# A change to a kernel

A Trainium2 kernel in Tile for eight cores. Each change is traced through the code before it is run; then its result is given, and at the end why.

## The inputs

From the reference program:

~~~python
kernel_name = 'mk_xattn_seq_d1_seqx_r2_5455ae'
~~~

The reference program's inputs, by name, type and shape, before any split over the cores:

~~~text
x: bfloat16 [32, 512, 512]
ctx_1024: bfloat16 [32, 77, 512]
L0_xattn_Wq: bfloat16 [512, 1024]
L0_xattn_bq: bfloat16 [1024]
L0_xattn_Wk: bfloat16 [512, 1024]
L0_xattn_bk: bfloat16 [1024]
L0_xattn_Wv: bfloat16 [512, 1024]
L0_xattn_bv: bfloat16 [1024]
L0_xattn_Wo: bfloat16 [1024, 512]
L0_xattn_bo: bfloat16 [512]
L0_xattn_ln_gamma: bfloat16 [512]
L0_xattn_ln_beta: bfloat16 [512]
~~~

## The kernel

This version passes the check below.

~~~python
from concourse import bass, mybir
from concourse.libnrt import (
    CoreAddress,
    get_dma_mask_from_physical,
    logical_to_physical_core_id,
)
from concourse.kernels.custom_comms.mesh import tile_mesh_allgather_device
from concourse.masks import make_identity
F32 = mybir.dt.float32
BF16 = mybir.dt.bfloat16
AF = mybir.ActivationFunctionType
ALU = mybir.AluOpType
AX = mybir.AxisListType
ET = mybir.EngineType
NC = 8
NB = 4
S = 512
D = 512
T = 77
H = 16
DH = 64
HD = H * DH
KT = D // 128
EPS = 1e-5
N_ARMS = 512
P_LIMIT = 2.0**56
R_LIMIT = 2.0**39
TINY = 2.0**-62
P_ = "L0_xattn_"
def input_shard_spec():
    ax = ("core_a", "core_b", "hbm")
    return {"x": (ax, None, None), "ctx_1024": (ax, None, None)}
def kernel(tc, ins, outs):
    nc = tc.nc
    out = outs[0]
    x, ctx = ins["x"], ins["ctx_1024"]
    Wq, Wk, Wv, Wo = (ins[P_ + n] for n in ("Wq", "Wk", "Wv", "Wo"))
    bq, bk, bv, bo = (ins[P_ + n] for n in ("bq", "bk", "bv", "bo"))
    gam, bet = ins[P_ + "ln_gamma"], ins[P_ + "ln_beta"]
    from contextlib import ExitStack
    with ExitStack() as es:
        cst = es.enter_context(tc.tile_pool(name="cst", bufs=1))
        landp = es.enter_context(tc.tile_pool(name="land", bufs=1))
        drp = es.enter_context(tc.tile_pool(name="landd", bufs=1, space=bass.MemoryType.DRAM))
        nc.scalar.preload_act_table_set("natural_log_exp_and_others")
        CN = NB * T
        x_sb = [cst.tile([128, 4, D], BF16, name=f"x{b}") for b in range(NB)]
        ctx_sb = cst.tile([128, 3, D], BF16, name="ctx_sb")
        wq_sb = [cst.tile([128, KT, 512], BF16, name=f"wq{i}") for i in range(2)]
        wk_sb = [cst.tile([128, KT, 512], BF16, name=f"wk{i}") for i in range(2)]
        wv_sb = [cst.tile([128, KT, 512], BF16, name=f"wv{i}") for i in range(2)]
        wo_sb = cst.tile([128, 8, D], BF16, name="wo")
        brow = cst.tile([24, 128], BF16, name="brow")
        grow = cst.tile([8, 128], BF16, name="grow")
        bvb = cst.tile([128, HD], BF16, name="bvb")
        bob = cst.tile([128, D], BF16, name="bob")
        cflat = ctx[:, :, :].rearrange("b t d -> (b t) d")
        def xload(b):
            nc.sync.dma_start(out=x_sb[b][:], in_=x[b].rearrange("(p j) d -> p j d", j=4))
        def wload(dst, src, i):
            nc.sync.dma_start(
                out=dst[i][:], in_=src[:, i * 512 : (i + 1) * 512].rearrange("(k p) n -> p k n", p=128)
            )
        def wqload(h):
            src = Wq[:, h * 512 : (h + 1) * 512].rearrange("(i k p) n -> i p k n", i=4, k=KT)
            for i in range(4):
                nc.sync.dma_start(out=wq_sb[h][32 * i : 32 * i + 32], in_=src[i])
        for i in (0, 2, 1):
            r1 = min(CN, (i + 1) * 128)
            nc.sync.dma_start(out=ctx_sb[: r1 - i * 128, i, :], in_=cflat[i * 128 : r1, :])
        for h in range(2):
            nc.sync.dma_start(
                out=x_sb[0][:, 2 * h : 2 * h + 2, :],
                in_=x[0].rearrange("(p j) d -> p j d", j=4)[:, 2 * h : 2 * h + 2, :],
            )
        nc.sync.dma_start(out=grow[0:4, :], in_=gam[:].rearrange("(k p) -> k p", p=128))
        nc.sync.dma_start(out=grow[4:8, :], in_=bet[:].rearrange("(k p) -> k p", p=128))
        wload(wk_sb, Wk, 0)
        nc.sync.dma_start(out=brow[8:16, :], in_=bk[:].rearrange("(k p) -> k p", p=128))
        nc.sync.dma_start(out=brow[0:8, :], in_=bq[:].rearrange("(k p) -> k p", p=128))
        for r, vec in ((16, gam), (20, bet)):
            nc.sync.dma_start(
                out=brow[r : r + 4, :].rearrange("k (i p) -> k i p", i=4),
                in_=vec[:].rearrange("(i k p) -> k i p", i=4, k=KT),
            )
        wload(wv_sb, Wv, 0)
        wqload(0)
        nc.sync.dma_start(out=bvb[:], in_=bv[:].partition_broadcast(128))
        wload(wk_sb, Wk, 1)
        xload(1)
        wqload(1)
        wload(wv_sb, Wv, 1)
        nc.sync.dma_start(out=bob[:], in_=bo[:].partition_broadcast(128))
        wo_v = Wo[:, :].rearrange("(g j f i) n -> f j i g n", g=4, j=4, f=2, i=32)
        wo_d = wo_sb[:].rearrange("p (g f) n -> f p g n", f=2)
        for j in range(4):
            for f in range(2):
                nc.sync.dma_start(out=wo_d[f, 32 * j : 32 * j + 32], in_=wo_v[f, j])
        xload(2)
        xload(3)
        wrm = cst.tile([128, 512], BF16, name="wrm")
        nc.vector.memset(wrm[:], 0.5)
        ident = cst.tile([128, 128], BF16, name="ident")
        make_identity(nc, ident[:])
        ones = cst.tile([128, 32], BF16, name="ones")
        nc.gpsimd.memset(ones[:], 1.0)
        vecf = cst.tile([128, 32], F32, name="vecf")
        epst = cst.tile([128, 1], F32, name="epst")
        nc.gpsimd.memset(epst[:], EPS)
        accP = cst.tile([128, NB * 8], F32, name="accP")
        accR = cst.tile([128, NB * 4 + 1], F32, name="accR")
        nc.gpsimd.memset(accP[:], 0.0)
        tiny = cst.tile([128, 1], F32, name="tiny")
        nc.gpsimd.memset(tiny[:], TINY)
        NF = NB * 12 + 1
        ok = cst.tile([128, NF], BF16, name="ok")
        okr = cst.tile([1, NF], BF16, name="okr")
        ok_all = cst.tile([1, NC, NF], BF16, name="ok_all")
        cnt = cst.tile([1, 2], F32, name="cnt")
        flag = cst.tile([1, 1], mybir.dt.int32, name="flag")
        mvc = cst.tile([128, 3, 2], F32, name="mvc")
        nc.gpsimd.memset(mvc[:], 1.0)
        kT = [cst.tile([128, CN], BF16, name=f"kT{m}") for m in range(8)]
        xcT = cst.tile([128, KT, 384], BF16, name="xcT")
        nc.gpsimd.memset(xcT[:, :, CN:], 0.0)
        vflat = [cst.tile([min(128, CN - i * 128), HD], BF16, name=f"vf{i}") for i in range(3)]
        v_sb = [vflat[0]] + [cst.tile([T, HD], BF16, name=f"v{b}") for b in range(1, NB)]
        chunks = [(b, 2 * h, 2, 0, D) for b in range(2) for h in range(2)]
        chunks += [(2, j, 1, 0, D) for j in range(4)] + [(3, 0, 1, 0, D)]
        chunks += [(3, j, 1, c, D // 2) for j in (1, 2, 3) for c in (0, D // 2)]
        K_LOC = 8
        land = []
        for k, (b, j0, nj, c0, ncol) in enumerate(chunks):
            if b < 2:
                land.append(drp.tile([7, 128, nj * ncol], BF16, name=f"land{k}"))
            else:
                land.append(landp.tile([128, NC, nj * ncol], BF16, name=f"land{k}"))
        def slot(k, i):
            return land[k][i, :, :] if chunks[k][0] < 2 else land[k][:, i + 1, :]
        wkp = es.enter_context(tc.tile_pool(name="work", bufs=2))
        pmm = es.enter_context(tc.tile_pool(name="pmm", bufs=2, space=bass.MemoryType.PSUM))
        pss = es.enter_context(tc.tile_pool(name="pss", bufs=2, space=bass.MemoryType.PSUM))
        pav = es.enter_context(tc.tile_pool(name="pav", bufs=1, space=bass.MemoryType.PSUM))
        es2 = es.enter_context(ExitStack())
        cc = es2.enter_context(
            tc.collective(
                replica_groups=[list(range(NC))],
                shared_outs=[t[:] for t in land] + [ok_all[:]],
                sems=len(chunks) + 3,
            )
        )
        res = {}
        def send(k, src):
            b, j0, nj, c0, ncol = chunks[k]
            js, cs = slice(j0, j0 + nj), slice(c0, c0 + ncol)
            for arm in tc.SwitchCoreId([ET.Pool, ET.SP], n=N_ARMS):
                rank = arm.logical % NC
                base = arm.logical - rank
                node = arm.node_id_4
                r0 = logical_to_physical_core_id(base, node)
                if rank == 0:
                    if k == 0:
                        cc.wait_entry_barrier(synchronizes=[])
                    inc = 0
                    for r in range(1, NC):
                        inc += get_dma_mask_from_physical(logical_to_physical_core_id(base + r, node), r0).bit_count()
                    if b < 2:
                        nc.sync.dma_start(out=out[b].rearrange("(p j) d -> p j d", j=4)[:, js, cs], in_=src)
                    cc.wait_inc(cc.sems[k], inc, acquire=[land[k][:]])
                    dst = out[:, :, :].rearrange("(c b) (p j) d -> b p c j d", c=NC, j=4)
                    if b < 2:
                        for c in range(1, NC):
                            nc.sync.dma_start(
                                out=dst[b, :, c, js, cs], in_=slot(k, c - 1).rearrange("p (j d) -> p j d", d=ncol)
                            )
                    else:
                        nc.sync.dma_start(
                            out=dst[b, :, :, js, cs].rearrange("p c j d -> p c (j d)"), in_=land[k][:]
                        )
                else:
                    to = CoreAddress.from_physical(r0)
                    mask = get_dma_mask_from_physical(arm.pa.phys, r0)
                    cc.remote_dma(
                        slot(k, rank - 1),
                        src.rearrange("p j d -> p (j d)"),
                        remote_sem=cc.sems[k],
                        pid=to.pnc,
                        routing_id=to.rid,
                        dma_engine_mask=mask,
                        local_sem=cc.sems[len(chunks) + 1] if k >= K_LOC else None,
                    )
                    if k == len(chunks) - 1:
                        cc.wait_inc(
                            cc.sems[len(chunks) + 1],
                            (len(chunks) - K_LOC) * mask.bit_count(),
                            acquire_for_writing=[res[i][:] for i in range(K_LOC, len(chunks))],
                            block_collective=True,
                        )
        es2.enter_context(tc.manual_schedule(engines={ET.PE, ET.Activation, ET.DVE}))
        NU = 4 * NB
        lnst = {}
        XB = 2
        xn4_t = cst.tile([128, 4, D], BF16, name="xn4")
        xn4 = {f"x{b}": xn4_t for b in range(XB, NB)}
        def ln_stats(key, i, ap, n, nt=4, aggr=True):
            if key not in lnst:
                st = wkp.tile([128, nt, 6], F32, name=f"st_{key}", tag="st")
                mv = mvc if key == "c" else wkp.tile([128, nt, 2], F32, name=f"mv_{key}", tag="mv")
                rs = wkp.tile([128, nt], F32, name=f"rs_{key}", tag="rs")
                lnst[key] = (st, mv, rs, {})
            st, mv, rs, _ = lnst[key]
            nc.vector.bn_stats(st[:n, i, :], ap)
            if aggr:
                nc.vector.bn_aggr(mv[:n, i, :], st[:n, i, :])
        def ln_rstd(key):
            st, mv, rs, _ = lnst[key]
            nc.scalar.activation(rs[:], mv[:, :, 1], AF.Ln, bias=epst[:])
            nc.scalar.activation(rs[:], rs[:], AF.Exp, scale=-0.5)
        def ln_norm(key, i, ap, n, eng=None):
            st, mv, rs, xns = lnst[key]
            if key in xn4:
                xn4_i = xn4[key][:, i, :]
                nc.vector.tensor_scalar(
                    xn4_i, ap, mv[:n, i, 0:1], rs[:n, i : i + 1], ALU.subtract, ALU.mult
                )
                return
            xn = wkp.tile([128, D], BF16, name=f"xn_{key}{i}", tag="xn", bufs=8)
            dst = xn[:n, :]
            if key != "c":
                dst = dst.rearrange("t (k i p) -> t k i p", k=KT, i=4)
                ap = ap.rearrange("t (i k p) -> t k i p", i=4, k=KT)
            (eng or nc.vector).tensor_scalar(dst, ap, mv[:n, i, 0:1], rs[:n, i : i + 1], ALU.subtract, ALU.mult)
            xns[i] = (xn, n)
        def act_stats(key, i, ap, n):
            mv = lnst[key][1]
            nm = wkp.tile([128, 1], F32, name=f"nm_{key}{i}", tag="nm")
            junk = wkp.tile([128, D], BF16, name=f"ju_{key}{i}", tag="ju", bufs=1)
            nc.scalar.activation(junk[:n], ap, AF.Identity, scale=-(D**-1.5), accum_out=nm[:n])
            nc.scalar.activation(junk[:n], ap, AF.Square, bias=nm[:n], scale=D**-0.5, accum_out=mv[:n, i, 1:2])
            nc.gpsimd.tensor_scalar(mv[:n, i, 0:1], nm[:n], -(D**0.5), None, ALU.mult)
        def x_stats(b, j):
            ln_stats(f"x{b}", j, x_sb[b][:, j, :], 128)
        def x_norm(b, j, eng=None):
            ln_norm(f"x{b}", j, x_sb[b][:, j, :], 128, eng)
            if b < XB:
                x_bias(b, j)
        def x_bias(b, j):
            nc.gpsimd.tensor_tensor(x_sb[b][:, j, :], x_sb[b][:, j, :], bob[:], ALU.add)
        def transp(xns, dst, ks, name, pool, tag, eng):
            v0 = 24 if dst is xcT else 16
            pt = pool.tile([128, len(ks), 512], BF16, name=f"pt_{name}{ks[0]}", tag=tag)
            for i, k in enumerate(ks):
                off = 0
                for _, (xn, n) in sorted(xns.items()):
                    nc.tensor.transpose(pt[:, i, off : off + n], xn[:n, k * 128 : (k + 1) * 128], ident[:n, :n])
                    off += n
            for i, k in enumerate(ks):
                g_, b_ = vecf[:, v0 + k : v0 + k + 1], vecf[:, v0 + 4 + k : v0 + 5 + k]
                if eng == "act":
                    nc.scalar.activation(dst[:, k, :off], pt[:, i, :off], AF.Identity, bias=b_, scale=g_)
                else:
                    nc.vector.tensor_scalar(dst[:, k, :off], pt[:, i, :off], g_, b_, ALU.mult, ALU.add)
        xsT, qT, pT, oT = {}, {}, {}, {}
        xa, xd = {}, {}
        def xb_write(b, j0, j1):
            if j0 == 0:
                xd[b] = drp.tile([S, D], BF16, name=f"xd{b}")
            (nc.sync if b == 2 else nc.gpsimd).dma_start(
                out=xd[b][:, :].rearrange("(p j) d -> p j d", j=4)[:, j0:j1, :], in_=xn4[f"x{b}"][:, j0:j1, :]
            )
        def xb_read(b):
            xa[b] = wkp.tile([128, 16, 128], BF16, name=f"xa{b}", tag="xa", bufs=1)
            xsT[b] = wkp.tile([128, KT, S], BF16, name=f"xsT{b}", tag="xsT")
            src = xd[b][:, :].rearrange("(m t j) d -> t j m d", m=4, j=4)
            for i in range(4):
                (nc.sync if b == 2 else nc.gpsimd).dma_start(
                    out=xa[b][32 * i : 32 * i + 32].rearrange("t (j m) c -> t j m c", j=4),
                    in_=src[:, :, :, 128 * i : 128 * i + 128],
                )
        def xb_transp(b, k, h):
            nc.vector.transpose(
                xsT[b][:, k, 256 * h : 256 * h + 256].rearrange("p (s t) -> p s t", t=32),
                xa[b][:, 8 * h : 8 * h + 8, 32 * k : 32 * k + 32],
            )
        def xb_affine(b, k, eng):
            g_, b_ = vecf[:, 16 + k : 17 + k], vecf[:, 20 + k : 21 + k]
            if eng == "act":
                nc.scalar.activation(xsT[b][:, k, :], xsT[b][:, k, :], AF.Identity, bias=b_, scale=g_)
            else:
                nc.vector.tensor_scalar(xsT[b][:, k, :], xsT[b][:, k, :], g_, b_, ALU.mult, ALU.add)
        def xT(b, ks, eng, pool=pav, tag=None):
            if ks[0] == 0:
                xsT[b] = wkp.tile([128, KT, S], BF16, name=f"xsT{b}", tag="xsT")
            transp(lnst[f"x{b}"][3], xsT[b], ks, f"x{b}", pool, tag or f"o{ks[0] // 2}", eng)
        def bank(name, where):
            pool = {"mm": pmm, "s": pss}.get(where, pav)
            return pool.tile([128, 512], F32, name=name, tag=where)
        def kproj(m, eng="dve", where="mm"):
            ps = bank(f"kps{m}", where)
            w = wk_sb[m // 4]
            for k in range(KT):
                nc.tensor.matmul(
                    ps[:, :CN],
                    w[:, k, (m % 4) * 128 : (m % 4 + 1) * 128],
                    xcT[:, k, :CN],
                    start=k == 0,
                    stop=k == KT - 1,
                )
            bias = vecf[:, 8 + m : 9 + m]
            if eng == "act":
                nc.scalar.activation(kT[m][:], ps[:, :CN], AF.Identity, bias=bias)
            else:
                nc.vector.tensor_scalar(kT[m][:], ps[:, :CN], bias, None, ALU.add)
        def vproj(i, n, where="mm"):
            r0, r1 = i * 128, min(CN, (i + 1) * 128)
            cs = slice(n * 512, (n + 1) * 512)
            ps = bank(f"vps{i}{n}", where)
            for k in range(KT):
                nc.tensor.matmul(
                    ps[:], xcT[:, k, r0 : r0 + 128], wv_sb[n][:, k, :], start=k == 0, stop=k == KT - 1
                )
            def finish():
                nc.vector.tensor_tensor(vflat[i][:, cs], ps[: r1 - r0, :], bvb[: r1 - r0, cs], ALU.add)
                for b in range(1, NB):
                    lo, hi = max(r0, b * T), min(r1, (b + 1) * T)
                    if lo < hi:
                        dst = v_sb[b][lo - b * T : hi - b * T, cs]
                        nc.sync.dma_start(out=dst, in_=vflat[i][lo - r0 : hi - r0, cs])
            return finish
        def unit(u):
            b, g = divmod(u, 4)
            if b < NB - 1:
                return b, 0, S, [[2 * g], [2 * g + 1]]
            return b, 128 * g, 128, [[0, 1, 2, 3], [4, 5, 6, 7]]
        def qproj(u, q2, where="mm"):
            b, t0, nt, prs = unit(u)
            ps = bank(f"qps{u}{q2}", where)
            qT[u, q2] = wkp.tile([128, S], BF16, name=f"qT{u}{q2}", tag="qT", bufs=4)
            for i, p in enumerate(prs[q2]):
                w = wq_sb[p // 4]
                c = slice(i * nt, (i + 1) * nt)
                for k in range(KT):
                    nc.tensor.matmul(
                        ps[:, c],
                        w[:, k, (p % 4) * 128 : (p % 4 + 1) * 128],
                        xsT[b][:, k, t0 : t0 + nt],
                        start=k == 0,
                        stop=k == KT - 1,
                    )
            n, p0 = len(prs[q2]), prs[q2][0]
            if n == 1:
                bias = vecf[:, p0 : p0 + 1]
                if q2 and u % 4:
                    nc.scalar.activation(qT[u, q2][:], ps[:], AF.Identity, bias=bias)
                else:
                    nc.vector.tensor_scalar(qT[u, q2][:], ps[:], bias, None, ALU.add)
            else:
                nc.vector.tensor_tensor(
                    qT[u, q2][:].rearrange("p (i t) -> p i t", i=n),
                    ps[:].rearrange("p (i t) -> p i t", i=n),
                    vecf[:, p0 : p0 + n].unsqueeze(2).to_broadcast([128, n, nt]),
                    ALU.add,
                )
        def scores(u):
            b, t0, nt, prs = unit(u)
            pT[u] = wkp.tile([T, 4, S], BF16, name=f"pT{u}", tag="pT", bufs=2)
            for q2 in range(2):
                sp = pss.tile([T, 2, S], F32, name=f"s{u}{q2}", tag="s")
                for i, p in enumerate(prs[q2]):
                    c = slice(i * nt, (i + 1) * nt)
                    for a in range(2):
                        nc.tensor.matmul(
                            sp[:, a, c],
                            kT[p][64 * a : 64 * a + 64, b * T : (b + 1) * T],
                            qT[u, q2][64 * a : 64 * a + 64, c],
                            start=True,
                            stop=True,
                        )
                n = 2 * u + q2
                nc.scalar.activation(
                    pT[u][:, 2 * q2 : 2 * q2 + 2, :], sp[:], AF.Exp, scale=0.125, accum_out=accP[:T, n : n + 1]
                )
        def head_cols(u):
            b, t0, nt, prs = unit(u)
            heads = []
            for q2 in range(2):
                for i, p in enumerate(prs[q2]):
                    for a in range(2):
                        heads.append((2 * p + a, pT[u][:, 2 * q2 + a, i * nt : (i + 1) * nt]))
            g0 = min(h for h, _ in heads) // 4
            return [(h, h % 4, slice((h // 4 - g0) * nt, (h // 4 - g0 + 1) * nt), src) for h, src in heads]
        def av(u):
            b, t0, nt, prs = unit(u)
            hc = head_cols(u)
            pd = pmm.tile([128, S], F32, name=f"pd{u}", tag="mm")
            for h, j, c, src in hc:
                nc.tensor.matmul(pd[32 * j : 32 * j + 32, c], ones[:T, :], src, start=True, stop=True)
            lr = wkp.tile([128, S], F32, name=f"lr{u}", tag="lr")
            cols = [slice(0, S)] if u < NU - 2 else [slice(0, S // 2), slice(S // 2, S)]
            for i, c in enumerate(cols if u == NU - 1 else [slice(0, S)]):
                nc.scalar.activation(lr[:, c], pd[:, c], AF.Ln, bias=tiny[:])
                nc.scalar.activation(lr[:, c], lr[:, c], AF.Exp, scale=-1.0, accum_out=accR[:, u + i : u + i + 1])
            pos = []
            for f in range(2):
                po = pav.tile([128, S], F32, name=f"po{u}{f}", tag=f"o{f}")
                pos.append(po)
                for h, j, c, src in hc:
                    c0 = h * DH + 32 * f
                    nc.tensor.matmul(
                        po[32 * j : 32 * j + 32, c], v_sb[b][:T, c0 : c0 + 32], src, start=True, stop=True
                    )
                oT[u, f] = wkp.tile([128, S], BF16, name=f"oT{u}{f}", tag="oT", bufs=16)
            for c in cols:
                for f in range(2):
                    nc.vector.tensor_tensor(oT[u, f][:, c], pos[f][:, c], lr[:, c], ALU.mult)
        def oproj(k, i):
            b, j0, nj, n0, ncol = chunks[k]
            j = j0 + i
            if i == 0:
                if b < 2:
                    res[k] = wkp.tile([128, nj, ncol], BF16, name=f"res{k}", tag="res", bufs=4)
                else:
                    res[k] = land[k][:, 0:1, :]
            ps = pmm.tile([128, 512], F32, name=f"ops{k}{i}", tag="mm")
            act = k == len(chunks) - 3
            for m in range(8):
                g, f = 2 * (m // 4) + m % 2, m // 2 % 2
                if b < NB - 1:
                    src = oT[4 * b + g, f][:, j * 128 : (j + 1) * 128]
                else:
                    src = oT[4 * b + j, f][:, g * 128 : (g + 1) * 128]
                w = wo_sb[:, 2 * g + f, n0 : n0 + ncol]
                nc.tensor.matmul(ps[:, :ncol], src, w, start=m == 0, stop=m == 7 and not act)
            xr = x_sb[b][:, j, n0 : n0 + ncol]
            if act:
                nc.tensor.matmul(ps[:, :ncol], ident[:], xr, start=False, stop=True)
                nc.scalar.activation(res[k][:, i, :], ps[:, :ncol], AF.Identity)
            else:
                nc.vector.tensor_tensor(res[k][:, i, :], ps[:, :ncol], xr, ALU.add)
            if i == nj - 1:
                send(k, res[k][:])
        def flags_check():
            nc.vector.tensor_scalar(ok[:, : NB * 8], accP[:], P_LIMIT, None, ALU.is_le)
            nc.vector.tensor_scalar(ok[:, NB * 8 :], accR[:], R_LIMIT, None, ALU.is_le)
        def flags_send():
            pf = bank("pf", "o0")
            nc.tensor.matmul(pf[:1, :NF], ones[:, :1], ok[:], start=True, stop=True)
            nc.vector.tensor_copy(okr[:], pf[:1, :NF])
            inc = cc.remote_dma_broadcast_einops(
                ok_all[:],
                okr[:],
                remote_sem=cc.sems[len(chunks)],
                repeat="R p f -> S p R f",
                local_sem=cc.sems[len(chunks) + 2],
            )
            cc.wait_inc(cc.sems[len(chunks)], inc, acquire=[ok_all[:]])
        def flags_reduce():
            cc.wait_inc(
                cc.sems[len(chunks) + 2],
                nc.gpsimd.remote_dma_broadcast_local_sem_inc,
                acquire_for_writing=[okr[:]],
                block_collective=True,
            )
            nc.vector.tensor_reduce(cnt[:, 0:1], ok_all[:], AX.XY, ALU.add)
            nc.vector.tensor_scalar(flag[:], cnt[:, 0:1], 128.0 * NC * NF - 0.5, None, ALU.is_lt)
        ctiles = [(ctx_sb[: min(128, CN - i * 128), i, :], min(128, CN - i * 128)) for i in range(3)]
        for i in range(2):
            ln_stats("c", i, *ctiles[i], 3, aggr=False)
        act_stats("c", 2, *ctiles[2])
        for i in range(2):
            nc.vector.bn_aggr(mvc[:, i, :], lnst["c"][0][:, i, :])
        ln_rstd("c")
        x_stats(0, 0)
        for j in (1, 3):
            act_stats("x0", j, x_sb[0][:, j, :], 128)
        wz = pmm.tile([128, 512], F32, name="warm", tag="mm")
        for i in range(10):
            nc.tensor.matmul(wz[:], wrm[:, :128], wrm[:], start=True, stop=True)
        pg = pmm.tile([128, 8], BF16, name="pg", tag="mm")
        nc.tensor.transpose(pg[:], grow[:], ident[:8, :8])
        for i, (ap, n) in enumerate(ctiles):
            ln_norm("c", i, ap, n)
        nc.vector.tensor_copy(vecf[:, 24:32], pg[:])
        for k in range(KT):
            pool, tag = (pav, f"o{k}") if k < 2 else (pss, "s")
            transp(lnst["c"][3], xcT, [k], "c", pool, tag, "dve")
        pb = pmm.tile([128, 24], BF16, name="pb", tag="mm")
        nc.tensor.transpose(pb[:], brow[:], ident[:24, :24])
        nc.vector.tensor_copy(vecf[:, 0:24], pb[:])
        x_stats(0, 2)
        kproj(0, "act")
        ln_rstd("x0")
        kproj(1, "act")
        for j in range(4):
            x_norm(0, j)
        kproj(2, "act", "s")
        v00 = vproj(0, 0, "s")
        xT(0, [0, 1], "dve")
        xT(0, [2], "dve")
        xT(0, [3], "act", pss, "s")
        kproj(3, "act")
        v00()
        qproj(0, 0)
        qproj(0, 1)
        kproj(4)
        oq = [(k, i) for k in range(len(chunks)) for i in range(chunks[k][2])]
        n_o = [0] * 5 + [1] * 3 + [2, 2, 1, 0] + [3, 2, 1, 2, 3]
        hooks = {}
        for nb in range(1, NB):
            u0 = 4 * (nb - 1)
            key = f"x{nb}"
            def at(u, p, f, *args):
                hooks.setdefault((u, p), []).append((f, args))
            if nb < XB:
                for j, (u, p) in enumerate([(0, "A"), (0, "B"), (0, "C"), (0, "E")]):
                    at(u, p, x_stats, nb, j)
                at(1, "A", ln_rstd, key)
                for j, p in enumerate("BCEE"):
                    at(1, p, x_norm, nb, j)
                continue
            stat_at, rstd_at, norm_at, read_at, bias_at, tr_at = {
                2: ("2B 2C 2E 3A", "3B", "3C 3C 3E 4A", "4B", "4E", "5E 6B 6E 6E"),
                3: ("4C 5B 5B 5C", "6A", "6B 6B 6B 6B", "7B", "7E", "9C 9C 10C 10C"),
            }[nb]
            for j, (st, nm, tr) in enumerate(zip(stat_at.split(), norm_at.split(), tr_at.split())):
                at(int(st[:-1]), st[-1], x_stats, nb, j)
                at(int(nm[:-1]), nm[-1], x_norm, nb, j)
                if nb == 2 and j % 2:
                    at(int(nm[:-1]), nm[-1], xb_write, nb, j - 1, j + 1)
                at(int(bias_at[:-1]), bias_at[-1], x_bias, nb, j)
                for h in range(2):
                    at(int(tr[:-1]), tr[-1], xb_transp, nb, j, h)
                at(int(tr[:-1]), tr[-1], xb_affine, nb, j, "dve")
            at(int(rstd_at[:-1]), rstd_at[-1], ln_rstd, key)
            if nb > 2:
                at(int(nm[:-1]), nm[-1], xb_write, nb, 0, 4)
            at(int(read_at[:-1]), read_at[-1], xb_read, nb)
        v_at = {1: (0, 1), 3: (1, 1), 7: (2, 1)}
        def hook(u, p):
            for f, args in hooks.pop((u, p), []):
                f(*args)
        for u in range(NU + 1):
            b, g = divmod(u, 4)
            nxt = b + 1 if b + 1 < NB else None
            if u:
                av(u - 1)
            if u < NU:
                scores(u)
            hook(u, "A")
            if nxt and g == 3:
                for _ in range(n_o[u]):
                    oproj(*oq.pop(0))
            if u + 1 < NU:
                qproj(u + 1, 0)
                hook(u, "B")
                q1 = "mm" if g == 3 or u == NU - 2 else "o0"
                if u == 0:
                    kproj(5, "act", "o0")
                    q1 = "mm"
                if u in v_at:
                    vproj(*v_at[u], "o0")()
                    q1 = "mm" if g == 3 else "o1"
                if nxt and nxt < XB and g == 2:
                    xT(nxt, [0, 1], "dve")
                    q1 = "mm"
                qproj(u + 1, 1, q1)
                hook(u, "C")
                if nxt and nxt < XB and g == 2:
                    xT(nxt, [2, 3], "act")
            if u == 0:
                kproj(6, "dve", "o1")
            if u == 1:
                kproj(7)
            if u in (2, 4):
                vproj(u // 2, 0)()
            if not (nxt and g == 3):
                for i in range(n_o[u]):
                    if u == NU and i == n_o[u] - 2:
                        flags_check()
                    if u == NU and i == n_o[u] - 1:
                        flags_send()
                    oproj(*oq.pop(0))
            hook(u, "E")
        assert not hooks and not oq
        flags_reduce()
        es2.close()
        bad = nc.values_load(
            flag[0:1, 0:1], engines=[ET.PE, ET.Activation, ET.DVE, ET.Pool], min_val=0, max_val=1
        )
        with tc.If(bad != 0, preferred_fallthrough_block=False):
            mine = drp.tile([NB, S, D], BF16, name="fb_mine")
            every = drp.tile([NC, NB, S, D], BF16, name="fb_all")
            for b in range(NB):
                key = f"f{b}"
                xr = [wkp.tile([128, 2, D], BF16, name=f"fx{b}{h}", tag="res", bufs=4) for h in range(2)]
                xv = x[b].rearrange("(p j) d -> p j d", j=4)
                for h in range(2):
                    nc.gpsimd.dma_start(out=xr[h][:], in_=xv[:, 2 * h : 2 * h + 2, :])
                for j in range(4):
                    ln_stats(key, j, xr[j // 2][:, j % 2, :], 128)
                ln_rstd(key)
                for j in range(4):
                    ln_norm(key, j, xr[j // 2][:, j % 2, :], 128)
                xs = wkp.tile([128, KT, S], BF16, name=f"fxsT{b}", tag="xsT")
                for ks in ([0, 1], [2, 3]):
                    transp(lnst[key][3], xs, ks, key, pav, f"o{ks[0] // 2}", "dve")
                fo = {}
                for g in range(4):
                    pt = wkp.tile([T, 4, S], BF16, name=f"fp{b}{g}", tag="pT", bufs=2)
                    for q2 in range(2):
                        p = 2 * g + q2
                        ps = pmm.tile([128, S], F32, name=f"fq{b}{p}", tag="mm")
                        for k in range(KT):
                            nc.tensor.matmul(
                                ps[:],
                                wq_sb[p // 4][:, k, (p % 4) * 128 : (p % 4 + 1) * 128],
                                xs[:, k, :],
                                start=k == 0,
                                stop=k == KT - 1,
                            )
                        q = wkp.tile([128, S], BF16, name=f"fqT{b}{p}", tag="qT", bufs=4)
                        nc.vector.tensor_scalar(q[:], ps[:], vecf[:, p : p + 1], None, ALU.add)
                        for a in range(2):
                            for j in range(4):
                                nm = f"{b}{p}{a}{j}"
                                c = slice(j * 128, (j + 1) * 128)
                                sp = pmm.tile([128, 512], F32, name=f"fs{nm}", tag="mm")
                                nc.tensor.matmul(
                                    sp[:, :T],
                                    q[64 * a : 64 * a + 64, c],
                                    kT[p][64 * a : 64 * a + 64, b * T : (b + 1) * T],
                                    start=True,
                                    stop=True,
                                )
                                sm = wkp.tile([128, 4], F32, name=f"fm{nm}", tag="fm")
                                nc.vector.tensor_reduce(sm[:, 0:1], sp[:, :T], AX.X, ALU.max)
                                nc.vector.tensor_scalar(sm[:, 1:2], sm[:, 0:1], -0.125, None, ALU.mult)
                                e = wkp.tile([128, T], BF16, name=f"fe{nm}", tag="fe")
                                nc.scalar.activation(
                                    e[:], sp[:, :T], AF.Exp, bias=sm[:, 1:2], scale=0.125, accum_out=sm[:, 2:3]
                                )
                                nc.vector.reciprocal(sm[:, 3:4], sm[:, 2:3])
                                en = wkp.tile([128, T], BF16, name=f"fn{nm}", tag="fn")
                                nc.vector.tensor_scalar(en[:], e[:], sm[:, 3:4], None, ALU.mult)
                                tp = pss.tile([T, 128], BF16, name=f"ft{nm}", tag="s")
                                nc.tensor.transpose(tp[:], en[:], ident[:])
                                nc.vector.tensor_copy(pt[:, 2 * q2 + a, c], tp[:])
                    for f in range(2):
                        po = pav.tile([128, S], F32, name=f"fpo{b}{g}{f}", tag=f"o{f}")
                        for j in range(4):
                            c0 = (4 * g + j) * DH + 32 * f
                            nc.tensor.matmul(
                                po[32 * j : 32 * j + 32, :], v_sb[b][:T, c0 : c0 + 32], pt[:, j, :], start=True, stop=True
                            )
                        fo[g, f] = wkp.tile([128, S], BF16, name=f"fo{b}{g}{f}", tag="oT", bufs=16)
                        nc.vector.tensor_copy(fo[g, f][:], po[:])
                for h in range(2):
                    r = wkp.tile([128, 2, D], BF16, name=f"fr{b}{h}", tag="res", bufs=4)
                    for i in range(2):
                        j = 2 * h + i
                        ps = pmm.tile([128, 512], F32, name=f"fops{b}{j}", tag="mm")
                        for m in range(8):
                            nc.tensor.matmul(
                                ps[:],
                                fo[m // 2, m % 2][:, j * 128 : (j + 1) * 128],
                                wo_sb[:, m, :],
                                start=m == 0,
                                stop=m == 7,
                            )
                        nc.vector.tensor_tensor(r[:, i, :], ps[:], x_sb[b][:, j, :], ALU.add)
                    nc.gpsimd.dma_start(
                        out=mine[b].rearrange("(p j) d -> p j d", j=4)[:, 2 * h : 2 * h + 2, :], in_=r[:]
                    )
            tile_mesh_allgather_device(tc, every[:], mine[:], replica_groups=[list(range(NC))])
            for c in range(NC):
                nc.gpsimd.dma_start(out=out[c * NB : (c + 1) * NB], in_=every[c])
~~~

## The check

Each version is built for the chip and then run in the instruction-level simulator with its race detector on. The run must end, and the outputs must be finite and agree with the reference within bounds. A version can fail by a data race, a semaphore race, a deadlock, NaN or inf, wrong values, a read of memory that it has not written, or a refusal by the build. The simulator fills memory that was never written with NaN and refuses most reads of bytes that still belong to an earlier tile. Tile gives a tile its slot at its first write; tiles of one tag take their slots in the order in which the code first writes them, while other ready work may be reordered; a deadlock over slots is found when the kernel is built.

## Change 1, to the kernel above

~~~diff
--- before.py
+++ after.py
@@ -202,20 +202,24 @@
         XB = 2
         xn4_t = cst.tile([128, 4, D], BF16, name="xn4")
         xn4 = {f"x{b}": xn4_t for b in range(XB, NB)}
-        def ln_stats(key, i, ap, n, nt=4, aggr=True):
+        def ln_new(key, nt=4):
+            st = wkp.tile([128, nt, 6], F32, name=f"st_{key}", tag="st")
+            mv = mvc if key == "c" else wkp.tile([128, nt, 2], F32, name=f"mv_{key}", tag="mv")
+            rs = wkp.tile([128, nt], F32, name=f"rs_{key}", tag="rs")
+            lnst[key] = (st, mv, rs, {})
+        def ln_stats(key, i, ap, n):
             if key not in lnst:
-                st = wkp.tile([128, nt, 6], F32, name=f"st_{key}", tag="st")
-                mv = mvc if key == "c" else wkp.tile([128, nt, 2], F32, name=f"mv_{key}", tag="mv")
-                rs = wkp.tile([128, nt], F32, name=f"rs_{key}", tag="rs")
-                lnst[key] = (st, mv, rs, {})
+                ln_new(key)
             st, mv, rs, _ = lnst[key]
             nc.vector.bn_stats(st[:n, i, :], ap)
-            if aggr:
-                nc.vector.bn_aggr(mv[:n, i, :], st[:n, i, :])
+            nc.vector.bn_aggr(mv[:n, i, :], st[:n, i, :])
         def ln_rstd(key):
             st, mv, rs, _ = lnst[key]
             nc.scalar.activation(rs[:], mv[:, :, 1], AF.Ln, bias=epst[:])
             nc.scalar.activation(rs[:], rs[:], AF.Exp, scale=-0.5)
+        def pool_rstd(key, i, ni=1, n=128):
+            st, mv, rs, _ = lnst[key]
+            nc.gpsimd.tensor_scalar(rs[:n, i : i + ni], mv[:n, i : i + ni, 1], EPS, -0.5, ALU.add, ALU.pow)
         def ln_norm(key, i, ap, n, eng=None):
             st, mv, rs, xns = lnst[key]
             if key in xn4:
@@ -247,7 +251,6 @@
         def x_bias(b, j):
             nc.gpsimd.tensor_tensor(x_sb[b][:, j, :], x_sb[b][:, j, :], bob[:], ALU.add)
         def transp(xns, dst, ks, name, pool, tag, eng):
-            v0 = 24 if dst is xcT else 16
             pt = pool.tile([128, len(ks), 512], BF16, name=f"pt_{name}{ks[0]}", tag=tag)
             for i, k in enumerate(ks):
                 off = 0
@@ -255,7 +258,7 @@
                     nc.tensor.transpose(pt[:, i, off : off + n], xn[:n, k * 128 : (k + 1) * 128], ident[:n, :n])
                     off += n
             for i, k in enumerate(ks):
-                g_, b_ = vecf[:, v0 + k : v0 + k + 1], vecf[:, v0 + 4 + k : v0 + 5 + k]
+                g_, b_ = vecf[:, 16 + k : 17 + k], vecf[:, 20 + k : 21 + k]
                 if eng == "act":
                     nc.scalar.activation(dst[:, k, :off], pt[:, i, :off], AF.Identity, bias=b_, scale=g_)
                 else:
@@ -464,13 +467,12 @@
             nc.vector.tensor_reduce(cnt[:, 0:1], ok_all[:], AX.XY, ALU.add)
             nc.vector.tensor_scalar(flag[:], cnt[:, 0:1], 128.0 * NC * NF - 0.5, None, ALU.is_lt)
         ctiles = [(ctx_sb[: min(128, CN - i * 128), i, :], min(128, CN - i * 128)) for i in range(3)]
+        ln_new("c", 3)
+        ln_new("x0")
         for i in range(2):
-            ln_stats("c", i, *ctiles[i], 3, aggr=False)
+            ln_stats("c", i, *ctiles[i])
+            pool_rstd("c", i)
         act_stats("c", 2, *ctiles[2])
-        for i in range(2):
-            nc.vector.bn_aggr(mvc[:, i, :], lnst["c"][0][:, i, :])
-        ln_rstd("c")
-        x_stats(0, 0)
         for j in (1, 3):
             act_stats("x0", j, x_sb[0][:, j, :], 128)
         wz = pmm.tile([128, 512], F32, name="warm", tag="mm")
@@ -478,18 +480,31 @@
             nc.tensor.matmul(wz[:], wrm[:, :128], wrm[:], start=True, stop=True)
         pg = pmm.tile([128, 8], BF16, name="pg", tag="mm")
         nc.tensor.transpose(pg[:], grow[:], ident[:8, :8])
-        for i, (ap, n) in enumerate(ctiles):
-            ln_norm("c", i, ap, n)
-        nc.vector.tensor_copy(vecf[:, 24:32], pg[:])
+        ptc = []
         for k in range(KT):
             pool, tag = (pav, f"o{k}") if k < 2 else (pss, "s")
-            transp(lnst["c"][3], xcT, [k], "c", pool, tag, "dve")
+            ptc.append(pool.tile([128, 512], BF16, name=f"pt_c{k}", tag=tag))
+        for i, (ap, n) in enumerate(ctiles):
+            if i == 2:
+                nc.vector.tensor_copy(vecf[:, 24:32], pg[:])
+                pool_rstd("c", i, 1, n)
+            ln_norm("c", i, ap, n)
+            xn = lnst["c"][3][i][0]
+            for k in range(KT):
+                nc.tensor.transpose(
+                    ptc[k][:, i * 128 : i * 128 + n], xn[:n, k * 128 : (k + 1) * 128], ident[:n, :n]
+                )
+        for k in range(KT):
+            nc.vector.tensor_scalar(
+                xcT[:, k, :CN], ptc[k][:, :CN], vecf[:, 24 + k : 25 + k], vecf[:, 28 + k : 29 + k], ALU.mult, ALU.add
+            )
+        x_stats(0, 0)
         pb = pmm.tile([128, 24], BF16, name="pb", tag="mm")
         nc.tensor.transpose(pb[:], brow[:], ident[:24, :24])
         nc.vector.tensor_copy(vecf[:, 0:24], pb[:])
         x_stats(0, 2)
         kproj(0, "act")
-        ln_rstd("x0")
+        pool_rstd("x0", 0, 4)
         kproj(1, "act")
         for j in range(4):
             x_norm(0, j)
~~~

### Trace

1. Hunks in order.
 - `ln_new` takes over tile creation (tags `st`, `mv`, `rs`, two slots each). `ln_stats` loses `nt` and `aggr`, and always aggregates.
 - `pool_rstd` is new: a Pool `tensor_scalar` reading `mv[..., 1]` and writing `rs` with add and pow.
 - `transp` loses the `xcT` case; its `vecf` columns are fixed at 16 and 20.
 - Start block: `ln_new("c", 3)` and `ln_new("x0")` come first. The context tiles are aggregated directly, each followed by a `pool_rstd`. `ln_rstd("c")` goes and `x_stats(0, 0)` moves down.
 - Context transposes: four tiles `ptc` (tags `o0`, `o1`, `s`, `s`), with the loop over context tile `i` outside and `k` inside. Four affine steps on DVE follow, then `x_stats(0, 0)`.
 - `ln_rstd("x0")` becomes `pool_rstd("x0", 0, 4)`.

2. Do any callers still use the dropped parameters? The calls left are `ln_stats("c", i, *ctiles[i])`, with ctiles holding (ap, n); `x_stats` with four arguments; and the fallback `ln_stats(key, j, ..., 128)`, whose key `f{b}` is not in `lnst`, so `ln_new(key)` makes nt=4. All match. `transp` is now called only by `xT` and by the fallback, both for x, where `v0` was 16 already. Every call agrees.

3. Are the `pool_rstd` operands legal? For "c", i=0: `rs[:128, 0:1]` is [128,1] and `mv[:128, 0:1, 1]` is [128,1], both F32. For "c", i=2, n = 308 - 256 = 52: [52,1] each. For "x0": `rs[:, 0:4]` is [128,4] and `mv[:, 0:4, 1]` is [128,4] with step 2. All lie in SBUF, and the Trainium skill bars GpSimd only from PSUM. Partitions start at 0 and dim 0 steps one row. Two immediates are given, with ops add then pow: (var + EPS)^-0.5, which equals the removed exp(-0.5·ln(var+eps)). The Trainium skill does not say whether Pool implements pow; that remains as residual risk. The base is positive, since a variance plus 1e-5 is above zero, so pow yields no NaN.

4. Who writes each byte that `pool_rstd` reads?
 - "c", 0 and 1: `bn_aggr(mv[:n, i, :], ...)` on DVE, straight before in the code.
 - "c", 2: `act_stats("c", 2, ...)` writes column 1 through `accum_out=mv[:n, i, 1:2]` for 52 rows, and Pool writes column 0 from `nm`. Both are earlier in the code.
 - "x0": columns 1 and 3 come from `act_stats`; column 0 from `x_stats(0, 0)`, now after the affine; column 2 from `x_stats(0, 2)`. `pool_rstd("x0", 0, 4)` follows all four.
 
 Each cross-engine edge is between tile accesses, so Tile emits the wait. `mvc` also has the Pool memset to 1.0; it precedes the aggregates in the code and is a tracked write-after-write.

5. Do `ln_norm` reads of `rs` hit unwritten bytes? `ln_norm("c", i, ap, n)` reads `rs[:n, i:i+1]`. i=0: 128 rows written by `pool_rstd("c", 0)`. i=1 likewise. i=2: rows 0..51, written in the branch `if i == 2` before the call. The old code filled all 128 rows of column 2; nobody reads rows 52..127 now. For x0 all 128×4 are written.

6. Can `act_stats("x0", j)` now fail because `x_stats(0, 0)` no longer creates `lnst["x0"]`? `ln_new("x0")` runs beforehand, so `mv = lnst[key][1]` resolves. The first write of `mv_x0` is now the ACT accumulator or the Pool mean for j=1. In tag `mv` this is the first tile, as `mvc` serves "c".

7. Slots of `st` and `rs`. `st`: st_c is written at bn_stats c0, st_x0 at `x_stats(0, 0)`, and st_x1 at hook (0,"A"), needing st_c freed; its last reader is bn_aggr c1, long before on DVE. `rs`: rs_c, rs_x0, then rs_x1 at (1,"A") on ACT, needing rs_c freed after `ln_norm` c2. DVE does that early in its fixed order. `nm` has two slots and three tiles: nm_x03 needs nm_c2 free, whose last readers are ACT's Square and Pool's mean. Of the other engines' work, Pool's mean waits only on ACT's earlier Identity pass. No loop.

8. PSUM space. `ptc` tiles are 512×2 = 1024 bytes, inside one bank. Tag `s` slots are sized by `sp`, 2×512×4 = 4096 bytes, two banks; two slots make four banks. With pmm two and pav two, that is eight, unchanged. ptc2 and ptc3 fill both `s` slots and ptc0/ptc1 fill `o0`/`o1`, so all four live at once without sharing a slot. First writes occur at i=0 for k=0,1,2,3, in tag order.

9. Does interleaving three transposes per bank with other banks lose data? For ptc[0]: i=0 writes columns 0..127, i=1 writes 128..255, i=2 writes 256..307. The Trainium skill's PSUM page says a 2-byte PE transpose overwrites, never accumulates, and clears bits but not data; it also wants runs that are even and 4-byte aligned. Byte offsets 0, 256 and 512 with lengths 128, 128 and 52 satisfy that. The affine reads `ptc[k][:, :CN]`, CN=308, exactly the written columns. `xcT[:, k, CN:]` keeps its Pool memset.

10. Can DVE read a bank while PE writes it? The affine loop follows all twelve transposes in the code, and it depends on the last write into its tile. Other tiles sit in other banks. The copy from `pg` is in a pmm bank; `wz` is in the other. This closes by bank separation plus Tile's same-bank tracking.

11. Deadlock across the fixed orders. PE: ten warm matmuls, pg, transposes of c0 (four), c1 (four), c2 (four), pb, kproj 0. DVE: stats and aggregates for c0 and c1, norm c0, norm c1, copy of pg, norm c2, four affines, `x_stats(0, 0)`, copy of pb, `x_stats(0, 2)`, x norms. The pg copy needs the PE item before the c0 transposes; norm c2 needs `pool_rstd`, which needs ACT only. The affines need the c2 transposes, needing norm c2. pb takes wz's slot, free after the warm-ups; kps0 needs pg's slot, freed by the copy. kproj(2) on `s` needs ptc2 released by its affine, which precedes it. ACT: act_stats for c2, x0 1 and x0 3, then kproj 0 waiting for the pb copy. No cycle.

12. The pb copy on DVE follows `x_stats(0, 0)`, whose input is a DMA issued early on the sync queue. That is delay only. `vecf[:, 24:32]` is copied before the affines read columns 24..31, and columns 0..23 before kproj's bias columns 8+m.

13. Pool neighbours. The Trainium skill warns that successive Pool instructions are not ordered across Q7 cores when one reads partitions another core wrote. Here `pool_rstd` reads column 1, written by DVE or ACT, and each lane reads its own partition; the Pool mean writes column 0. The hazard does not apply. Pool has no fixed order, so the scheduler places these by dependency; `x_bias(0, j)` still follows the norm reading `x_sb`. No semaphore of the collective is touched.

14. Weighing: no unwritten read, slot cycle, bank clash or index error appeared. The riskiest new access is the read of `mv[:, 0:4, 1]` by `pool_rstd("x0", 0, 4)`, fed by two engines; it is closed by standing after `x_stats(0, 2)` and both `act_stats` calls. The one unsupported point is pow on Pool, which would show as a build refusal. The version is expected to pass.

Verdict before the run: it passes the check (chance of passing: 87 in 100).

### Result

The version was refused by the build.

~~~text
AssertionError: tensor_scalar on nc.gpsimd: op0=add and op1=pow must each be one of bypass, add, subtract, mult, max, min, is_equal, is_gt, is_ge, is_le, is_lt, the Pool engine's TENSOR_SCALAR op set (neuron-cc: NCC_IXCG966 "Instruction engine check failed (Pool)"; a bit-vector op pair is a Vector-engine-only form there, NCC_IBIR766). not_equal and the bit-vector ops run on nc.vector.tensor_scalar; divide, pow, mod and abs_max on neither engine's tensor_scalar
~~~

## Trying a fix

Steps 3 and 14 name this risk: pow on Pool. The message refuses `op0=add and op1=pow` in `pool_rstd`, added by the change, and bars pow on DVE. The repair must supply (var + EPS)^-0.5 per column; ScalarE's Ln and Exp do, sliced in the helper, so all three calls stand.

~~~diff
--- before.py
+++ after.py
@@ -220,5 +220,6 @@
         def pool_rstd(key, i, ni=1, n=128):
             st, mv, rs, _ = lnst[key]
-            nc.gpsimd.tensor_scalar(rs[:n, i : i + ni], mv[:n, i : i + ni, 1], EPS, -0.5, ALU.add, ALU.pow)
+            nc.scalar.activation(rs[:n, i : i + ni], mv[:n, i : i + ni, 1], AF.Ln, bias=epst[:n])
+            nc.scalar.activation(rs[:n, i : i + ni], rs[:n, i : i + ni], AF.Exp, scale=-0.5)
         def ln_norm(key, i, ap, n, eng=None):
             st, mv, rs, xns = lnst[key]
~~~

Both functions already run on ScalarE in `ln_rstd`, so no pow is left. The new risk is ACT's fixed order: context tile 2 is handled after the three `act_stats` calls and before `kproj(0, "act")`, and DVE's norm waits for it. Those calls need inputs, Pool's means and, for context tile 2, Pool's memset of `mvc`. The x0 pair waits for `x_stats(0, 2)`, which needs nothing later from ACT. No cycle or new tile appears; a fault hidden in the regrouped transposes is the remaining doubt. Chance of passing: 90 in 100.

The patched version passed the check.

The run confirms that the build accepts the patched version and that it passes the check; it was not run on a chip. The patch cures the fault. It gives up the move of the inverse root to Pool, so `pool_rstd` now misnames its engine. In ACT's fixed order, `act_stats("c", 2, ...)` now stands behind two Ln and Exp pairs that wait for DVE's aggregates.

## Why change 1 failed

The deciding rule comes from the message: both ops of a Pool `tensor_scalar` must belong to that instruction's op set, whatever the shapes and memory of its operands. Before the change `ln_rstd` took the inverse root on ScalarE, from the table set that `preload_act_table_set` names, so no ALU op had to supply it.

On a chip. The build refuses this version, so no program exists and nothing reaches a chip.

The trace in hindsight. Step 3 reached the right op and left it open as "residual risk". Step 14 calls it "the one unsupported point" and still forecasts a pass at 87. Step 3 checked shapes, memory and partitions, but nothing it cites shows that Pool's `tensor_scalar` takes pow, and the forecast gave that gap too little weight.

The printed code gave a warning: the kernel before the change uses no pow on any engine. Its Pool arithmetic is `ALU.mult` in `act_stats` and `ALU.add` in `x_bias`, and its inverse root is built from Ln and Exp. The op list itself is not in the printed code; it is a rule of the builder.

Step 11 is incomplete for norm c2: besides `pool_rstd`, that norm reads the mean in `mv[:n, i, 0:1]`, which `act_stats` forms on Pool. No cycle follows from that, since the mean waits on ACT's Identity pass. The patched version, which keeps the regrouped transposes and the new DVE order, built and passed.

To carry over. When a change moves arithmetic to Pool's `tensor_scalar`, check each ALU op against that instruction's op set; pow is refused there and on DVE's `tensor_scalar` too, and an op used nowhere else in the kernel should weigh heavily against a pass.
